# A change to a kernel

A Trainium2 kernel in raw Bass. Each change is traced through the code before it is run; then its result is given, and at the end why.

## The inputs

From the reference program:

~~~python
kernel_name = 'mk_flamingo_gated_d4_seqx_r8_4c2d30'
~~~

The reference program's inputs, by name, type and shape:

~~~text
x: float32 [16, 56, 256]
ctx_512: float32 [16, 1500, 64]
g_xattn: float32 [4]
g_ffn: float32 [4]
L0_xattn_Wq: float32 [256, 256]
L0_xattn_Wkv_expand: float32 [512, 64]
L0_xattn_Wout: float32 [256, 256]
L0_ffn_router_weight: float32 [64, 256]
L0_ffn_router_bias: float32 [64]
L0_ffn_expert_bias: float32 [64, 256]
L1_xattn_Wq: float32 [2048, 256]
L1_xattn_w_kc_q: float32 [16, 128, 192]
L1_xattn_w_kc_kv: float32 [16, 128, 64]
L1_xattn_W_qr: float32 [16, 192, 64]
L1_xattn_W_kr: float32 [16, 64, 64]
L1_xattn_Wo: float32 [256, 2048]
L1_ffn_w_gate: float32 [1024, 256]
L1_ffn_w_up: float32 [1024, 256]
L1_ffn_w_down: float32 [256, 1024]
L2_xattn_Wq: float32 [2048, 256]
L2_xattn_w_kc_q: float32 [16, 128, 192]
L2_xattn_w_kc_kv: float32 [16, 128, 64]
L2_xattn_W_qr: float32 [16, 192, 64]
L2_xattn_W_kr: float32 [16, 64, 64]
L2_xattn_Wo: float32 [256, 2048]
L2_ffn_SU_ug: float32 [256]
L2_ffn_SU_dp: float32 [1024]
L2_ffn_Wscale_ug: float32 [2048]
L2_ffn_Wscale_dp: float32 [256]
L2_ffn_W_up: float32 [1024, 256]
L2_ffn_W_gate: float32 [1024, 256]
L2_ffn_W_down: float32 [256, 1024]
L3_xattn_Wq: float32 [256, 256]
L3_xattn_Wkv_expand: float32 [512, 64]
L3_xattn_Wout: float32 [256, 256]
L3_ffn_router_w: float32 [8, 256]
L3_ffn_w_gate_up: float32 [8, 256, 1024]
L3_ffn_w_down: float32 [8, 512, 256]
L3_ffn_shared_gate_up: float32 [256, 1024]
L3_ffn_shared_down: float32 [512, 256]
~~~

## The kernel

This version passes the check below. Parts that the changes do not touch are left out, as marked.

~~~python
from contextlib import ExitStack
import numpy as np
import concourse.bass as bass
from concourse import mybir
F32 = mybir.dt.float32
F32R = mybir.dt.float32r
BF16 = mybir.dt.bfloat16
ACT = mybir.ActivationFunctionType
ALU = mybir.AluOpType
X = mybir.AxisListType.X
B, S, C = 16, 56, 256
T = B * S
TP = 2 * S
NT = T // TP
HALF = T // 2
CC = C // 128
LK, DC = 1500, 64
NH = 16
HP = NH // 2
HD = C // NH
SK = 64
KT, KP = 12, 125
DQ = 192
# ... lines 24 to 27 left out
FF = 1024
EPS = 1e-5
MASKED = -3.0e38
ROUND = 12582912.0
# ... lines 32 to 63 left out
    def __init__(self, eng, sem):
        self.eng, self.sem, self.n = eng, sem, 0
# ... lines 66 to 69 left out
class Arena:
    ROW = 8
    def __init__(self, nc, name, words):
        self.nc, self.name, self.words, self.made = nc, name, words, 0
        self.ctx = ExitStack()
        self.base = -(-nc.sbuf_base // 32) * 32
        self.ctx.enter_context(nc.sbuf_tensor(name, [128, words], F32))
        self.taken = []
    def place(self, name, shape, dt):
        words = -(-int(np.prod(shape[1:])) * mybir.dt.size(dt) // (4 * self.ROW)) * self.ROW
        at = 0
# ... lines 81 to 96 left out
class Alloc:
    def __init__(self, nc, ctx, stage, arena):
        self.nc, self.ctx, self.stage, self.arena = nc, ctx, stage, arena
    def sb(self, name, shape, dt=F32):
        if self.arena is None:
            return self.ctx.enter_context(self.nc.sbuf_tensor(f"{self.stage}_{name}", shape, dt))
        buffer, where = self.arena.place(f"{self.stage}_{name}", shape, dt)
        self.ctx.callback(self.arena.free, where)
        return buffer
    def ps(self, name, shape, dt=F32):
        return self.ctx.enter_context(self.nc.psum_tensor(f"{self.stage}_{name}", shape, dt))
    def sem(self, name):
        s = self.nc.alloc_semaphore(f"{self.stage}_{name}")
        USED.append(s)
        return s
class Weights:
    def __init__(self, nc, g, stage):
        self.ctx = ExitStack()
        self.a = Alloc(nc, self.ctx, stage, g.arena)
        self.loads, self.zeros, self.pads = [], [], []
        self.cleared = self.a.sem("cleared")
        self.padded = self.a.sem("padded")
        self.came = self.a.sem("came")
    def put(self, shape, *loads):
        buffer = self.a.sb("", shape)
        self.loads += [(buffer if part is None else part(buffer), src) for part, src in loads]
        return buffer
# ... lines 124 to 135 left out
    def load(self, sp):
        if self.zeros:
            sp.wait_ge(self.cleared, len(self.zeros))
        for dst, src in self.loads:
            sp.dma_start(dst, src).then_inc(self.came, 16)
# ... lines 141 to 144 left out
        self.loads, self.zeros, self.pads = [], [], []
# ... lines 146 to 152 left out
def keep_busy(pe, g, to, count):
    for _ in range(count):
        pe.matmul(to, g.ident[:, :], g.ident[:, :], start=True, stop=True)
class Norm:
    GROUPS = ((0, 5), (5, 6), (6, 7), (7, 8))
    def __init__(self, nc, a, g, turned=None, moments=False, split=None, name="ln"):
# ... lines 159 to 248 left out
        g, at = self.g, slice(t, t + 1)
# ... lines 250 to 267 left out
        done = a.sem("done")
# ... lines 269 to 298 left out
    w.wq = w.put([128, CC, C], (None, d[f"L{layer}_wq"].rearrange("(c p) n -> p c n", p=128)))
# ... lines 300 to 303 left out
def causal_attention(nc, g, d, layer, weights, ahead, later=None, loads=None):
    gate = g.gates[0:TP, layer:layer + 1]
    NP = B // 2
    with ExitStack() as ctx:
        a = Alloc(nc, ctx, f"xattn{layer}", g.arena)
        wq, wkv, wo, ctxT, causal, headmask = weights.wq, weights.wkv, weights.wo, weights.ctxT, weights.causal, weights.headmask
# ... lines 310 to 329 left out
        ps_t = a.ps("ps_t", [128, 2, 512])
        ps_o = a.ps("ps_o", [128, 512])
        ps_y = a.ps("ps_y", [128, 512])
# ... lines 333 to 345 left out
        x_done = a.sem("x_done")
# ... lines 347 to 350 left out
        with nc.Block() as block:
# ... lines 352 to 472 left out
            def _(act):
# ... lines 474 to 506 left out
                def take_output(p):
                    act.wait_ge(o_done, p + 1)
                    act.copy(oT[:, :, p * TP:(p + 1) * TP].rearrange("q c (e s) -> q c e s", e=2),
                             ps_o[:, 0:256].rearrange("q (c e s) -> q c e s", c=2, e=2)[:, :, :, 0:S]).then_inc(o_taken, 1)
# ... lines 511 to 556 left out
                def add(p):
                    dve.wait_ge(y_done, p + 1)
                    dve.scalar_tensor_tensor(out=g.x[:, p, :], in0=ps_y[0:TP, 0:C], scalar=gate, in1=g.x[:, p, :],
                                             op0=ALU.mult, op1=ALU.add).then_inc(x_done, 1)
                    take_moments(dve, g, p, x_done, p + 1, following.stats_done).then_inc(following.mv_ready, 1)
# ... lines 562 to 582 left out
def top8_ffn(nc, g, weights, later):
    E = 64
    gate = g.gates[0:TP, 4:5]
    with ExitStack() as ctx:
# ... lines 587 to 597 left out
        ps_t = a.ps("ps_t", [128, 2, 512])
        ps_y = a.ps("ps_y", [128, 2, 512])
# ... lines 600 to 611 left out
        x_done = a.sem("x_done")
# ... lines 613 to 677 left out
def wait_from(eng, sem, value):
    if not (isinstance(value, int) and value <= 0):
        eng.wait_ge(sem, value)
def latent_outputs(a, norm):
    return dict(ps=norm.turned, folded=a.sem("folded"), taken=a.sem("folded_taken"))
# ... lines 683 to 694 left out
class LatentFirst:
    THIRD = LK // 3
    MAX_ROWS = 32
    def __init__(self, nc, g, d, layer):
        self.d = d
        self.ctx = ExitStack()
        self.a = a = Alloc(nc, self.ctx, f"latent{layer}", g.arena)
        self.raw_came = [a.sem(f"raw_came{u}") for u in range(2)]
        self.rawT_came = [a.sem(f"rawT_came{u}") for u in range(2)]
        self.kA_came = [a.sem(f"kA_came{u}") for u in range(3)]
        self.tables, self.tablesT, self.filled, self.marked, self.roped, self.val_ready, self.product, self.keys_roped, self.high_ready, self.low_ready = (
            a.sem(n) for n in ("tables", "tablesT", "filled", "marked", "roped", "val_ready", "product", "keys_roped", "high_ready", "low_ready"))
# ... lines 707 to 716 left out
        self.val = [a.sb("val0", [KP, KT, DC + 1])]
# ... lines 718 to 729 left out
        for to, v, at, n in ((0, 0, 0, DC), (0, 1, DC // 2, DC // 2), (DC // 2, 1, 0, DC // 2)):
# ... lines 731 to 733 left out
        u, at = b % 3, b % 2 * DC
# ... lines 735 to 739 left out
    def load(self, sp):
        for b in range(2):
            self.load_columns(sp, b)
            sp.dma_start(self.ropeT[b * DC:b * DC + DC, :, :], self.d["rope_kT"].rearrange("(v p) n -> p v n", v=2)).then_inc(self.tablesT, 16)
        self.load_rows(sp, 0)
        sp.dma_start(self.rope[:, :, :, :], self.d["rope_k"].rearrange("v p (t e) -> p v t e", t=KT)).then_inc(self.tables, 16)
# ... lines 746 to 758 left out
        at, x = self.part(m), self.rawT[p % 2]
# ... lines 760 to 764 left out
        at, x = self.part(m), self.rawT[p % 2]
# ... lines 766 to 801 left out
    both = lambda name, n: [d[name].rearrange("r (j e i) -> r j e i", j=HP, e=2)[:, :, e, :] for e in range(2)]
    w.wqrT = w.put([128, HP, DQ], *((lambda v, e=e: v[64 * e:64 * e + 64, :, :], both("L1_wqrT", DQ)[e]) for e in range(2)))
    w.wkrT = w.put([128, HP, 2, DC], *((lambda v, e=e: v[64 * e:64 * e + 64, :, e, :], both("L1_wkrT", DC)[e]) for e in range(2)))
    w.zeros = [w.wkrT]
    w.wcqT = w.put([DQ // 2, 2, NH, HK], (None, d["L1_wcqT"].rearrange("i (u h k) -> i u h k", u=2, h=NH)))
    w.wq = w.put([128, NH, C], (None, d["L1_wq"].rearrange("k (h n) -> k h n", h=NH)))
# ... lines 808 to 811 left out
class PlainFold:
    IC = DQ // 2
    def __init__(self, a, w, js, ps_z, ps_y, ps_a):
        self.w, self.js, self.ps_z, self.ps_y, self.ps_a = w, js, ps_z, ps_y, ps_a
        self.steps = len(js) + 2
        self.z = a.sb("fold_z", [self.IC, 2, 2, 2, DC])
        self.y = a.sb("fold_y", [128, 2, 2, 2, DC])
        self.z_done, self.z_ready, self.y_done, self.y_ready, self.a_done, self.a_ready = (
            a.sem(f"fold_{n}") for n in ("z_done", "z_ready", "y_done", "y_ready", "a_done", "a_ready"))
# ... lines 821 to 875 left out
    def take_a(self, act, i):
        act.wait_ge(self.a_done, i + 1)
        src = self.ps_a[:, i % 2, :].rearrange("p (c e v n) -> p c e v n", c=CC, e=2, v=2)
# ... lines 879 to 881 left out
def queries_plain(nc, g, d, q, fold, w, first):
    with ExitStack() as ctx:
# ... lines 884 to 889 left out
        ps_y = a.ps("ps_y", [128, 2, 512])
        ps_q = a.ps("ps_q", [128, 2, 512])
        rest = PlainFold(a, w, range(HP // 2, HP), ps_z, ps_y, ps_q)
        q_done, q_taken = a.sem("q_done"), a.sem("q_taken")
        with nc.Block() as block:
# ... lines 895 to 923 left out
            def _(act):
# ... lines 925 to 930 left out
                for n in range(2 * HP):
                    j, h = n // 2, n % 2
                    act.wait_ge(q_done, n + 1)
                    act.copy(q[:, j, h * HALF:(h + 1) * HALF], ps_q[:, n % 2, 0:HALF]).then_inc(q_taken, 1)
                    if n == 3:
                        first.high_keys(act, 0)
# ... lines 937 to 953 stand in the diff
    NU = QUADS * 2 * 3
# ... lines 955 to 965 stand in the diff
        Gl = [nc.alloc_sbuf_tensor_at(f"q2_G_low{k}", [128, CC, 2, 4 * LO], F32R, offset=g.q_at + 4 * T * 2 * (k + 1)) for k in range(QUADS - 1)]
        Gl.append(a.sb("G_low", [128, CC, 2, 4 * LO], F32R))
        ps_g = a.ps("ps_g", [128, 2, 2, 512])
        ps_q = a.ps("ps_q", [128, 2, 2, 512])
        norm = Norm(nc, a, g, turned=ps_q[:, 1, :, :], moments=True, split=(xh, xl))
        with ExitStack() as folding:
            b = Alloc(nc, folding, "q2_out", g.arena)
# ... lines 973 to 1009 stand in the diff
                    for c in range(CC):
                        last = pe.matmul(ps_g[:, h // 2 % 2, h % 2, c * DQ:(c + 1) * DQ], wq[:, h, c * 128:(c + 1) * 128], wcq[:, h, :],
                                         start=True, stop=True)
                    last.then_inc(g_done, 1)
                pe.wait_ge(came_o, 48)
                out_weights_tensor(pe, f, wkv, wo)
# ... lines 1016 to 1022 stand in the diff
                    if n >= 2:
                        pe.wait_ge(u_scaled, 4 * (n - 1))
                    for v in range(2):
                        for c in range(CC):
                            at, x = (3 * k + t) * 128, slice(h * HALF, (h + 1) * HALF)
                            to, high, low = ps_g[:, n % 2, v, 0:HALF], G[:, c, v, at:at + 128], Gl[k][:, c, v, t * 128:(t + 1) * 128]
# ... lines 1029 to 1031 left out
                        last.then_inc(u_done, 1)
                def narrow(n):
                    k, group, t = n // 6, n // 3, n % 3
                    if t == 0 and group >= 2:
                        pe.wait_ge(q_taken, 2 * group - 2)
                    for v in range(2):
                        pe.wait_ge(u_ready, 2 * n + v + 1)
# ... lines 1039 to 1042 left out
                    last.then_inc(q_done, 1)
                for n in range(0, NU + 2, 2):
                    if n < NU:
                        wide(n)
                        wide(n + 1)
                    if n >= 2:
                        narrow(n - 2)
# ... lines 1050 to 1058 stand in the diff
                    act.copy(G[:, :, :, h * LO:(h + 1) * LO],
                             ps_g[:, h // 2 % 2, h % 2, 0:CC * DQ].rearrange("p (c v n) -> p c v n", c=CC, v=2)).then_inc(g_ready, 1)
                out_weights_scalar(act, f, fold)
                norm.scalar_tiles(act)
                for group in range(2 * QUADS):
# ... lines 1064 to 1066 left out
                    for bank in range(2):
                        act.wait_ge(q_done, 3 * group + 2 + bank)
                        act.copy(q[:, 2 * k + bank, h * HALF:(h + 1) * HALF], ps_q[:, group % 2, bank, 0:HALF]).then_inc(q_taken, 1)
# ... lines 1070 to 1111 left out
def latent_attention(nc, g, d, layer, q, n, magnitudes=None):
    ROUND = KT // 2
    AFTER = ((2, 2, 2, 2, 1, 1), (2, 2, 2, 2, 2, 1))
    G8 = NH * S
    GH = G8 // 2
    QTL = G8 // 128
# ... lines 1118 to 1128 stand in the diff
        n.rawT.append(a.sb("rawT1", [128, 2, LK]))
        n.kA.append(a.sb("kA2", [128, LK], F32R))
        n.kB.append(a.sb("kB2", [128, LK], F32R))
        n.raw.append(a.sb("raw1", [KP, KT, DC]))
        n.val.append(a.sb("val1", [KP, KT, DC + 1]))
        kA, kB, val = n.kA, n.kB, n.val
# ... lines 1135 to 1143 left out
        osb = a.sb("osb", [128, QTL, DC])
# ... lines 1145 to 1151 left out
        psW = a.ps("psW", [128, 3, 512])
        psS = a.ps("psS", [128, 2, 2, 512])
        psO = a.ps("psO", [128, 512])
        sums = psO[:, 0:QTL * (DC + 1)].rearrange("p (c n) -> p c n", n=DC + 1)
# ... lines 1156 to 1164 left out
        with nc.Block() as block:
# ... lines 1166 to 1239 left out
            def _(pe):
# ... lines 1241 to 1251 left out
                def scores(b, t):
# ... lines 1253 to 1259 left out
                    to, at = psS[0:KP, t % 2, :, :], slice(t * KP, (t + 1) * KP)
                    for h in range(2):
                        pe.matmul(to[:, h, 0:GH], kA[u][:, at], qA[u][:, h * GH:(h + 1) * GH], start=True, stop=False)
                        last = pe.matmul(to[:, h, 0:GH], kB[u][:, at], qB[b % 2][:, h * GH:(h + 1) * GH], start=False, stop=True)
                    last.then_inc(scores_done, 1)
                def attend(b, t):
                    pe.wait_ge(exp_done, b * KT + t + 1)
                    if t == 0:
                        pe.wait_ge(n.val_ready, b + 1)
# ... lines 1269 to 1283 stand in the diff
                for x in range(NX):
                    score_for_max(0, x, alone=True)
                turn_maxima(0)
                for b in range(B):
                    ahead = b + 1 < B
                    x = 0
                    for half in range(2):
                        for i in range(ROUND):
# ... lines 1292 to 1298 stand in the diff
                            attend(b, half * ROUND + i)
                            if i == 0 and half == 0 and b:
                                if ahead:
                                    pe.wait_ge(max_ready, (b + 1) * NX + x)
# ... lines 1303 to 1307 left out
            def _(act):
                def high_queries(b):
                    if b >= 2:
                        act.wait_ge(qA_came[(b - 2) % 3], 64 * set_turn(b - 2))
                        act.wait_ge(ql_ready, b - 1)
# ... lines 1313 to 1319 stand in the diff
                    act.activation(w[t % ROUND][:, :].rearrange("p (h n) -> p h n", h=2), psS[0:KP, t % 2, :, 0:GH], ACT.Exp).then_inc(exp_done, 1)
                high_queries(0)
                high_queries(1)
                for b in range(B):
# ... lines 1324 to 1334 left out
            def _(dve):
                def maximum(b, x, alone=False):
                    j, m = x // 3, x % 3
                    bank = (spare if alone and j % 2 else psW)[:, m, :]
                    dve.wait_ge(max_scores, b * NX + x + 1)
                    dve.tensor_reduce(bank[:, THIRD + j:THIRD + j + 1], bank[:, 0:THIRD], mybir.AxisListType.X, ALU.max).then_inc(max_ready, 1)
# ... lines 1341 to 1348 left out
                def take_maxima(b):
                    dve.wait_ge(max_turned, b + 1)
                    dve.wait_ge(cleared, 6)
                    dve.wait_ge(mask_came, 16)
                    wait_from(dve, scores_done, (b - 1) * KT)
                    dve.tensor_tensor(qB[b % 2][64:64 + MAX_ROWS, :].rearrange("p (c n) -> p c n", n=128),
                                      psW[0:MAX_ROWS, 0, 0:128].unsqueeze(1).to_broadcast([MAX_ROWS, QTL, 128]), mask[:, :, :], ALU.mult).then_inc(row_ready, 1)
                def normalise(b):
                    dve.wait_ge(av_done, (b + 1) * KT // 2)
                    dve.reciprocal(rec[:, :], sums[:, :, DC]).then_inc(rec_ready, 1)
# ... lines 1359 to 1367 stand in the diff
                    dve.tensor_reduce(lanes[(m + 1) % 2][:, 0:1] if m + 1 < PIECES else magnitudes, lanes[m % 2][:, :], X, ALU.add,
                                      apply_absolute_value=True).then_inc(lanes_summed, 1)
                if magnitudes is not None:
                    dve.memset(lanes[0][:, 0:1], 0.0).then_inc(lanes_summed, 1)
                dve.wait_ge(cleared, 6)
                for x in range(NX):
                    maximum(0, x, alone=True)
                maxima(0, alone=True)
                take_maxima(0)
                for b in range(B):
# ... lines 1378 to 1389 stand in the diff
                    if magnitudes is not None:
# ... lines 1391 to 1397 stand in the diff
        a = Alloc(nc, ctx, f"out{layer}", g.arena)
        ps = a.ps("ps", [128, 2, 512])
        ps_w = a.ps("ps_w", [128, 512])
        y_done, x_done, stats_done = a.sem("y_done"), a.sem("x_done"), a.sem("stats_done")
# ... lines 1402 to 1452 left out
    ahead = following(nc, g, d)
    latent_output(nc, g, layer, g.q, g.fold, ahead)
    return ahead
def butterflies(eng, step, v, w, done, levels=(4, 2, 1)):
    src, dst = v, w
    for h in levels:
        pick = lambda t, k: t.rearrange("p (a u h) n -> p u a h n", u=2, h=h)[:, k, :, :, :]
        step(eng.tensor_tensor(pick(dst, 0), pick(src, 0), pick(src, 1), ALU.add))
        last = eng.tensor_tensor(pick(dst, 1), pick(src, 0), pick(src, 1), ALU.subtract)
        if h != levels[-1]:
            step(last)
        src, dst = dst, src
    last.then_inc(done, 1)
class TernaryWeights(Weights):
    def __init__(self, nc, g, d):
# ... lines 1468 to 1476 left out
        self.wb = a.sb("wb", [128, 3, 2 * FF], BF16)
# ... lines 1478 to 1514 left out
def ternary_ffn(nc, g, w, ahead):
    NF = FF // 128
    NPX = NT // 2
    with ExitStack() as ctx:
        a = Alloc(nc, ctx, "ffn1", g.arena)
        had256, had128, wb, identb, ws, unround = w.had256, w.had128, w.wb, w.identb, w.ws, w.unround
        xs = a.sb("xs", [TP, NT, C])
        xq = a.sb("xq", [TP, NT, C], BF16)
        xqT = a.sb("xqT", [128, CC, T], BF16)
# ... lines 1524 to 1528 left out
        h = a.sb("h", [TP, 2, FF])
        h2 = a.sb("h2", [TP, 2, FF])
        hT = a.sb("hT", [128, NF, TP])
        ys = a.sb("ys", [TP, 2, FF])
        yq = a.sb("yq", [TP, FF], BF16)
        yqT = a.sb("yqT", [128, NF, TP], BF16)
# ... lines 1535 to 1546 stand in the diff
            @block.sync
            def _(sp):
                ahead.load(sp)
                ahead.wait(sp)
            @block.gpsimd
            def _(pool):
                ahead.clear(pool)
                step = Chain(pool, pool_chain)
                for t in range(NT):
                    pool.wait_ge(first_level, t + 1)
# ... lines 1557 to 1559 left out
            def _(pe):
                def rotate_rows(p):
                    if p == 3:
                        pe.wait_ge(x_taken, 2)
                    for t in (2 * p, 2 * p + 1):
                        for c in range(CC):
                            last = pe.matmul(rotated_rows[p][0:TP, (t % 2) * C:(t % 2 + 1) * C], g.xnT[:, c, t * TP:(t + 1) * TP], had256[:, c, :],
                                             start=(c == 0), stop=(c == CC - 1))
                    last.then_inc(xh_done, 1)
                def turn_rows(p):
                    pe.wait_ge(xq_ready, p + 1)
                    if p >= 1:
                        pe.wait_ge(xqT_ready, p)
                    tb = ps_t[:, 0, :].bitcast(BF16)
                    for t in (2 * p, 2 * p + 1):
                        for c in range(CC):
# ... lines 1576 to 1592 stand in the diff
                        pe.wait_ge(xqT_ready, NPX)
# ... lines 1594 to 1602 stand in the diff
                    last.then_inc(h_turned, 1)
# ... lines 1604 to 1609 stand in the diff
                    for k in range(NF):
                        last = pe.matmul(rotated_h(t)[0:TP, k // 4, (k % 4) * 128:(k % 4 + 1) * 128], hT[:, k, :], had128[:, :],
                                         start=True, stop=True)
# ... lines 1613 to 1653 stand in the diff
                    turn_quantised(t)
                    down(t)
            @block.scalar
            def _(act):
                def round_rows(p):
                    at = slice(2 * p, 2 * p + 2)
                    act.wait_ge(x_taken, 2 * p + 2)
                    act.activation(xq[:, at, :], xs[:, at, :], ACT.Identity, bias=unround[0:TP, 0:1]).then_inc(xq_ready, 1)
                def take_rows(p):
                    act.wait_ge(xq_turned, p + 1)
# ... lines 1664 to 1670 stand in the diff
                    act.activation(h[:, t % 2, :].rearrange("p (n m) -> p n m", n=2), ps_gu[0:TP, 0:2, :], ACT.Silu,
                                   scale=su[:, 0, t:t + 1]).then_inc(silu_done, 1)
                def take_h(t):
                    act.wait_ge(h_turned, t + 1)
                    if t >= 1:
                        act.wait_ge(y_done, t)
                    act.copy(hT[:, :, :].rearrange("p (u k) n -> p u (k n)", u=2), turned_h(t)[:, :, 0:4 * TP]).then_inc(hT_ready, 1)
                def round_quantised(t):
                    act.wait_ge(y_taken, t + 1)
                    if t >= 1:
                        act.wait_ge(yq_turned, t)
                    act.activation(yq[:, :], ys[:, t % 2, :], ACT.Identity, bias=unround[0:TP, 0:1]).then_inc(yq_ready, 1)
                def take_quantised(t):
                    act.wait_ge(yq_turned, t + 1)
                    if t >= 1:
                        act.wait_ge(o_done, t)
                    act.copy(yqT[:, :, :].rearrange("p k n -> p (k n)"), ps_t[:, 0, :].bitcast(BF16)[:, 0:NF * TP]).then_inc(yqT_ready, 1)
                round_rows(0)
                take_rows(0)
                round_rows(1)
                silu(0)
# ... lines 1692 to 1708 stand in the diff
                    round_quantised(t)
                    take_quantised(t)
            @block.vector
            def _(dve):
                step = Chain(dve, chain)
                def rows(p):
                    at = slice(2 * p, 2 * p + 2)
                    dve.wait_ge(xh_done, p + 1)
                    bank = rotated_rows[p][0:TP, :]
# ... lines 1718 to 1720 left out
                    for t in (2 * p, 2 * p + 1):
                        dve.tensor_scalar(xs[:, t, :], bank[:, (t % 2) * C:(t % 2 + 1) * C], rx[:, t:t + 1], ROUND,
                                          ALU.mult, ALU.add).then_inc(x_taken, 1)
                    dve.tensor_scalar(su[:, 1, at], sx[:, at], 1.0 / 16.0, ws[0:TP, 1:2], ALU.mult, ALU.mult)
                    dve.tensor_scalar(su[:, 0, at], sx[:, at], 1.0 / 16.0, ws[0:TP, 0:1], ALU.mult, ALU.mult).then_inc(su_ready, 1)
# ... lines 1726 to 1731 stand in the diff
                    dve.wait_ge(product_done, t + 1)
                    if t >= 2:
                        dve.wait_ge(h_turned, t - 1)
                    v, z = (y[:, u, :].rearrange("p (k n) -> p k n", n=128) for y in (h, h2))
                    butterflies(dve, step, v, z, first_level, (4,))
                def quantise(t):
                    at, u, bank = slice(t, t + 1), t % 2, rotated_h(t)[0:TP, :, :]
                    dve.wait_ge(y_done, t + 1)
                    step(dve.tensor_reduce(r2[:, at], bank, mybir.AxisListType.XY, ALU.max, apply_absolute_value=True))
                    step(dve.tensor_scalar(s2[:, at], r2[:, at], 1.0 / 127.0, 32.0 * 1e-5 / 127.0, ALU.mult, ALU.max))
                    step(dve.reciprocal(r2[:, at], s2[:, at]))
                    if t >= 2:
                        dve.wait_ge(yq_ready, t - 1)
                    dve.tensor_scalar(ys[:, u, :].rearrange("p (a n) -> p a n", a=2), bank, r2[:, at], ROUND,
                                      ALU.mult, ALU.add).then_inc(y_taken, 1)
                    step(dve.tensor_scalar(s2[:, at], s2[:, at], 1.0 / 32.0, ws[0:TP, 2:3], ALU.mult, ALU.mult))
                def add(t):
                    dve.wait_ge(o_done, t + 1)
                    dve.scalar_tensor_tensor(out=g.x[:, t, :], in0=ps_t[0:TP, 1, 0:C], scalar=s2[:, t:t + 1], in1=g.x[:, t, :],
                                             op0=ALU.mult, op1=ALU.add).then_inc(x_done, 1)
                for p in range(NPX):
# ... lines 1753 to 1764 stand in the diff
                add(NT - 1)
class HadamardWeights(Weights):
    def __init__(self, nc, g, d):
        Weights.__init__(self, nc, g, "ffn2_w")
        chunks = lambda v: v.rearrange("(c p) n -> p c n", p=128)
        self.had256 = self.put([128, CC, C], (None, chunks(d["had256"])))
# ... lines 1771 to 1824 left out
        (wd_ready, fold_done, fold_ready, xr_done, x_high, x_low, u_done, g_done, s_ready, h_ready, y_done, x_done, pool_chain) = (
            a.sem(n) for n in ("wd_ready", "fold_done", "fold_ready", "xr_done", "x_high_ready", "x_low_ready",
                               "u_done", "g_done", "s_ready", "h_ready", "y_done", "x_done", "pool_chain"))
# ... lines 1828 to 1922 left out
    w.before = w.put([TP, TP], (None, d["before"]))
# ... lines 1924 to 1933 left out
def experts_ffn(nc, g, d, weights, out):
    F4 = F3 // 128
    gate = g.gates[0:TP, 7:8]
    with ExitStack() as ctx:
        a = Alloc(nc, ctx, "ffn3", g.arena)
        rw, later, before, numbers, wsgu, wsdn = weights.rw, weights.later, weights.before, weights.numbers, weights.wsgu, weights.wsdn
# ... lines 1940 to 1958 left out
        inner = a.sb("inner", [128, 2, F3])
# ... lines 1960 to 1963 left out
        ps_t = a.ps("ps_t", [128, 2, 512])
# ... lines 1965 to 1977 left out
        with nc.Block() as block:
# ... lines 1979 to 2009 left out
            def _(pe):
# ... lines 2011 to 2059 left out
                def down(j, expert):
                    pe.wait_ge(innerT_ready, j + 1)
                    if j >= 2:
                        pe.wait_ge(y_ready, j - 1)
                    for k in range(F4):
                        w = wdn[:, bass.ds(expert, 1), k, :].rearrange("p e n -> p (e n)")
                        last = pe.matmul(ps_d[:, j % 2, 0:C], innerT[:, j % 2, k, :], w, start=(k == 0), stop=(k == F4 - 1))
                    last.then_inc(down_done, 1)
# ... lines 2068 to 2194 left out
def program(nc, d, out):
    USED.clear()
    with ExitStack() as ctx:
# ... lines 2198 to 2204 left out
        g.ident = a.sb("ident", [128, 128])
# ... lines 2206 to 2210 left out
        with ExitStack() as latent:
# ... lines 2212 to 2220 left out
            w.ctx.close()
            w = ahead
            top8_ffn(nc, g, w, later)
# ... lines 2224 to 2231 stand in the diff
            hadamard_ffn(nc, g, w, ahead)
            clear_semaphores(nc)
            w.ctx.close()
            first, kept = g.arena.base, list(ahead.a.arena.taken)
            g.arena.ctx.close()
        w, w.a.arena = ahead, g.arena
        g.arena = Arena(nc, "arena3", LAST_WORDS)
        g.arena.keep(first, kept)
        w.settled()
        ahead = experts_weights(nc, g, d)
        causal_attention(nc, g, d, 3, w, ahead, Nothing, loads=lambda sp: load_experts(g, d, sp))
# ... lines 2243 to 2248 left out
def layouts(i):
# ... lines 2250 to 2262 left out
    for n in (1, 2):
# ... lines 2264 to 2268 left out
        wqrT = w["W_qr"].transpose(2, 0, 1)
# ... lines 2270 to 2297 left out
~~~

## The check

Each version is built for the chip and then run in the instruction-level simulator with its race detector on. The run must end, and the outputs must be finite and agree with the reference within bounds. A version can fail by a data race, a semaphore race, a deadlock, NaN or inf, wrong values, a read of memory that it has not written, or a refusal by the build. The simulator fills memory that was never written with NaN and refuses most reads of bytes that still belong to an earlier tile. The race detector takes semaphore waits and drains, with what follows from them, as order. Queue order serves between TensorE's matmuls and transposes, except in the row-tile case below; on another engine it does not order a compute instruction's write after an earlier compute instruction's read, whatever the distance. It also counts as data races, when nothing orders them, two engines on one PSUM bank and 32-partition quadrant, reads included; two matmuls from different row tiles of one tiling mode into one bank and quadrant; and two Pool instructions in which different Q7 cores both read or both write the same 16 partitions, the cores being counted from each operand's start partition. A wait on an engine's compute instruction covers its earlier compute instructions. Most reads of SBUF or PSUM bytes last written under another tensor's name are refused, padding included.

## Change 1, to the kernel above

~~~diff
--- before.py
+++ after.py
@@ -937,17 +937,50 @@
             @block.vector
             def _(dve):
                 norm.vector(dve)
-def roped_weights(nc, g, d):
-    w = Weights(nc, g, "q2_w")
-    wqr = d["L2_wqrT"].rearrange("r (v j e i) -> r v j e i", v=2, j=HP, e=2)
-    wkr = d["L2_wkrT"].rearrange("r (j e n) -> r j e n", j=HP, e=2)
-    w.wqrT = w.put([128, 2, HP, 2, DQ // 2], *((lambda b, e=e, v=v: b[64 * e:64 * e + 64, v, :, e, :], wqr[:, v, :, e, :])
-                                               for e in range(2) for v in range(2)))
-    w.wkrT = w.put([128, HP, 2, DC], *((lambda b, e=e: b[64 * e:64 * e + 64, :, e, :], wkr[:, :, e, :]) for e in range(2)))
-    w.zeros = [w.wqrT, w.wkrT]
-    w.wcq = w.put([128, NH, DQ], (None, d["L2_wcq"].rearrange("k (h i) -> k h i", h=NH)))
-    w.wq = w.put([128, NH, C], (None, d["L2_wq"].rearrange("k (h n) -> k h n", h=NH)))
-    return w
+class RopedWeights(Weights):
+    def __init__(self, nc, g, d):
+        Weights.__init__(self, nc, g, "q2_w")
+        wqr = d["L2_wqrT"].rearrange("r (v j e i) -> r v j e i", v=2, j=HP, e=2)
+        wkr = d["L2_wkrT"].rearrange("r (j e n) -> r j e n", j=HP, e=2)
+        self.kept = ExitStack()
+        self.z = Alloc(nc, self.kept, "q2", g.arena).sb("z", [128, 3 * (NH // 4), 2, 2, DC])
+        self.wcq = self.put([128, NH, DQ], (None, d["L2_wcq"].rearrange("k (h i) -> k h i", h=NH)))
+        self.wq = self.put([128, NH, C], (None, d["L2_wq"].rearrange("k (h n) -> k h n", h=NH)))
+        self.small = ExitStack()
+        a = Alloc(nc, self.small, "q2_small", g.arena)
+        self.wqrT, self.wkrT = a.sb("wqrT", [128, 2, HP, 2, DQ // 2]), a.sb("wkrT", [128, HP, 2, DC])
+        self.small_loads = [(self.wqrT[64 * e:64 * e + 64, v, :, e, :], wqr[:, v, :, e, :]) for e in range(2) for v in range(2)]
+        self.small_loads += [(self.wkrT[64 * e:64 * e + 64, :, e, :], wkr[:, :, e, :]) for e in range(2)]
+        self.zeros = [self.wqrT, self.wkrT]
+        self.small_came, self.z_done, self.z_ready = self.a.sem("small_came"), self.a.sem("z_done"), self.a.sem("z_ready")
+    def load(self, sp):
+        sp.wait_ge(self.cleared, len(self.zeros))
+        for dst, src in self.small_loads:
+            sp.dma_start(dst, src).then_inc(self.small_came, 16)
+        Weights.load(self, sp)
+    def fold_banks(self, bank):
+        self.bank = bank
+    def fold_tensor(self, pe, n):
+        k, t = n // 3, n % 3
+        flat = lambda v, e: self.wqrT[:, v, :, :, :].rearrange("p j e i -> p (j e i)")[:, e]
+        if n == 0:
+            pe.wait_ge(self.small_came, 16 * len(self.small_loads))
+        if n >= 2:
+            pe.wait_ge(self.z_ready, n - 1)
+        for v in range(2):
+            to = self.bank[n % 2][:, v * 128:(v + 1) * 128]
+            if t == 1:
+                for r in range(2):
+                    last = pe.matmul(to[64 * r:64 * r + 64, :], flat(v, slice(n * 128 + 64 * r, n * 128 + 64 * r + 64)),
+                                     self.wkrT[:, 2 * k + r, :, :], start=True, stop=True, tile_position=(0, 64 * r))
+            else:
+                last = pe.matmul(to, flat(v, slice(n * 128, n * 128 + 128)), self.wkrT[:, 2 * k + t // 2, :, :], start=True, stop=True)
+        last.then_inc(self.z_done, 1)
+    def fold_scalar(self, act, n):
+        act.wait_ge(self.z_done, n + 1)
+        act.copy(self.z[:, n, :, :, :].rearrange("p v e n -> p (v e n)"), self.bank[n % 2][:, 0:256]).then_inc(self.z_ready, 1)
+    def folded(self, pe):
+        pe.wait_ge(self.z_ready, 3 * (NH // 4))
 def queries_roped(nc, g, d, q, fold, w, first):
     LO = DQ // 2
     QUADS = NH // 4
@@ -955,11 +988,10 @@
     BUF = 3
     with ExitStack() as ctx:
         a = Alloc(nc, ctx, "q2", g.arena)
-        wqrT, wkrT, wcq, wq = w.wqrT, w.wkrT, w.wcq, w.wq
+        wcq, wq, z = w.wcq, w.wq, w.z
         rope = a.sb("rope", [128, 4, 3, S])
         came_o = a.sem("came_o")
         G = a.sb("G", [128, CC, 2, NH * LO], F32R)
-        z = a.sb("z", [128, 3 * QUADS, 2, 2, DC])
         ur = a.sb("u_roped", [128, BUF, 4, HALF])
         xh = nc.alloc_sbuf_tensor_at("q2_x_high", [128, CC, T], F32R, offset=g.xnT_at)
         xl = a.sb("x_low", [128, CC, T], F32R)
@@ -973,37 +1005,23 @@
             wkv = b.sb("wkv", [128, NH, DC])
             wo = b.sb("wo", [128, NH, C])
         w.ctx.close()
+        ctx.callback(w.kept.close)
         first.place()
         f = latent_outputs(a, norm)
-        z_done, z_ready, g_done, g_ready, g_low, u_done, u_scaled, u_ready, q_done, q_taken = (
-            a.sem(n) for n in ("z_done", "z_ready", "g_done", "g_ready", "g_low", "u_done", "u_scaled", "u_ready", "q_done", "q_taken"))
-        flat = lambda v, e: wqrT[:, v, :, :, :].rearrange("p j e i -> p (j e i)")[:, e]
+        g_done, g_ready, g_low, u_done, u_scaled, u_ready, q_done, q_taken = (
+            a.sem(n) for n in ("g_done", "g_ready", "g_low", "u_done", "u_scaled", "u_ready", "q_done", "q_taken"))
         with nc.Block() as block:
             @block.sync
             def _(sp):
                 sp.dma_start(wkv[:, :, :], d["L2_wkv"].rearrange("k (h n) -> k h n", h=NH)).then_inc(came_o, 16)
                 sp.dma_start(wo[:, :, :], d["L2_wo"].rearrange("k (h n) -> k h n", h=NH)).then_inc(came_o, 16)
                 sp.dma_start(rope[:, :, :, :], d["rope_q"]).then_inc(came_o, 16)
-                sp.wait_ge(z_done, 3 * QUADS)
                 sp.wait_ge(g_done, NH)
                 sp.wait_ge(f["folded"], HP)
                 first.load(sp)
                 first.store(sp)
             @block.tensor
             def _(pe):
-                for n in range(3 * QUADS):
-                    k, t = n // 3, n % 3
-                    if n >= 2:
-                        pe.wait_ge(z_ready, n - 1)
-                    for v in range(2):
-                        to = ps_q[:, 0, n % 2, v * 128:(v + 1) * 128]
-                        if t == 1:
-                            for r in range(2):
-                                last = pe.matmul(to[64 * r:64 * r + 64, :], flat(v, slice(n * 128 + 64 * r, n * 128 + 64 * r + 64)),
-                                                 wkrT[:, 2 * k + r, :, :], start=True, stop=True, tile_position=(0, 64 * r))
-                        else:
-                            last = pe.matmul(to, flat(v, slice(n * 128, n * 128 + 128)), wkrT[:, 2 * k + t // 2, :, :], start=True, stop=True)
-                    last.then_inc(z_done, 1)
                 for h in range(NH):
                     if h >= 4:
                         pe.wait_ge(g_low, h - 3)
@@ -1016,7 +1034,6 @@
                 pe.wait_ge(f["taken"], HP)
                 norm.tensor(pe)
                 pe.wait_ge(norm.low_ready, NT)
-                pe.wait_ge(z_ready, 3 * QUADS)
                 pe.wait_ge(g_low, NH)
                 def wide(n):
                     k, h, t = n // 6, n // 3 % 2, n % 3
@@ -1050,9 +1067,6 @@
                         narrow(n - 1)
             @block.scalar
             def _(act):
-                for n in range(3 * QUADS):
-                    act.wait_ge(z_done, n + 1)
-                    act.copy(z[:, n, :, :, :].rearrange("p v e n -> p (v e n)"), ps_q[:, 0, n % 2, 0:256]).then_inc(z_ready, 1)
                 norm.root(act)
                 for h in range(NH):
                     act.wait_ge(g_done, h + 1)
@@ -1118,11 +1132,9 @@
     NX = 3 * QTL
     THIRD, MAX_ROWS = n.THIRD, n.MAX_ROWS
     NPAIR = B // 2
-    HALVES = [[], []]
-    for c in range(QTL):
-        for r, many in ((0, 128),) if c != 3 else ((0, 64), (64, 64)):
-            e = (c * 128 + r) // GH
-            HALVES[e].append((c * 128 + r - e * GH, c, r, many))
+    LAST = QTL - 1
+    def queries_of(c, r):
+        return (c % 2 * GH + (c // 2 * 128 + r)) if c < LAST else r // 64 * GH + LAST * 64
     with ExitStack() as ctx:
         a = Alloc(nc, ctx, f"latent{layer}", g.arena)
         ctx.callback(n.ctx.close)
@@ -1269,15 +1281,17 @@
                         wait_from(pe, o_ready, b)
                     for c in range(QTL):
                         for r in range(0, 128, 64):
-                            last = pe.matmul(sums[r:r + 64, c, :], w[t % ROUND][:, c * 128 + r:c * 128 + r + 64], val[b % 2][:, t, :],
+                            last = pe.matmul(sums[r:r + 64, c, :], w[t % ROUND][:, queries_of(c, r):queries_of(c, r) + 64], val[b % 2][:, t, :],
                                              start=(t == 0 and c == 0), stop=(t == KT - 1), tile_position=(0, r), skip_group_check=True)
                     if t % 2:
                         last.then_inc(av_done, 1)
                 def turn_output(b):
                     pe.wait_ge(o_ready, b + 1)
+                    for c in range(0, LAST, 2):
+                        pe.transpose(psW[:, 0, c * 64:c * 64 + 128], osb[:, c:c + 2, :].rearrange("p c n -> p (c n)"), g.ident[:, :])
                     for e in range(2):
-                        for at, c, r, many in HALVES[e]:
-                            last = pe.transpose(psW[0:DC, e, at:at + many], osb[r:r + many, c, :], g.ident[r:r + many, r:r + many])
+                        last = pe.matmul(psW[e * 64:e * 64 + 64, 0, LAST * 64:GH], osb[:, LAST, :], g.ident[:, e * 64:e * 64 + 64],
+                                         start=True, stop=True, tile_position=(0, e * 64))
                     last.then_inc(out_turned, 1)
                 keep_busy(pe, g, psO[:, 0:128], 18)
                 pe.wait_ge(cleared, 6)
@@ -1292,7 +1306,7 @@
                             scores(b, half * ROUND + i)
                             for _ in range(AFTER[half][i] if ahead else 0):
                                 if x == sum(AFTER[0]):
-                                    wait_from(pe, out_taken, 2 * b)
+                                    wait_from(pe, out_taken, b)
                                 score_for_max(b + 1, x)
                                 x += 1
                         for i in range(ROUND):
@@ -1313,7 +1327,7 @@
                     act.copy(qh[b % 2][:, :].rearrange("p (j s) -> p j s", s=S), q[:, :, b * S:(b + 1) * S]).then_inc(qh_ready, 1)
                 def take_output(b):
                     act.wait_ge(out_turned, b + 1)
-                    act.copy(q[0:64, :, b * S:(b + 1) * S], psW[0:DC, 0, 0:GH].rearrange("p (j s) -> p j s", s=S)).then_inc(out_taken, 1)
+                    act.copy(q[:, :, b * S:(b + 1) * S], psW[:, 0, 0:GH].rearrange("p (j s) -> p j s", s=S)).then_inc(out_taken, 1)
                 def exp(b, t):
                     act.wait_ge(scores_done, b * KT + t + 1)
                     wait_from(act, av_done, (b * KT + t - ROUND) // 2 + 1)
@@ -1359,9 +1373,6 @@
                     dve.wait_ge(rec_ready, b + 1)
                     wait_from(dve, out_turned, b)
                     dve.tensor_tensor(osb[:, :, :], sums[:, :, 0:DC], rec[:, :].unsqueeze(2).to_broadcast([128, QTL, DC]), ALU.mult).then_inc(o_ready, 1)
-                def take_output(b):
-                    dve.wait_ge(out_turned, b + 1)
-                    dve.tensor_copy(q[64:128, :, b * S:(b + 1) * S], psW[0:DC, 1, 0:GH].rearrange("p (j s) -> p j s", s=S)).then_inc(out_taken, 1)
                 def sum_magnitudes(m):
                     dve.wait_ge(lanes_came[m % 2], 16 * (m // 2 + 1))
                     dve.wait_ge(lanes_summed, m + 1)
@@ -1378,12 +1389,8 @@
                     ahead = b + 1 < B
                     if b:
                         normalise(b - 1)
-                    for x in range(sum(AFTER[0]) if ahead else 0):
-                        maximum(b + 1, x)
-                    if b:
-                        take_output(b - 1)
                     if ahead:
-                        for x in range(sum(AFTER[0]), NX):
+                        for x in range(NX):
                             maximum(b + 1, x)
                         maxima(b + 1)
                         take_maxima(b + 1)
@@ -1391,7 +1398,6 @@
                         sum_magnitudes(2 * b)
                         sum_magnitudes(2 * b + 1)
                 normalise(B - 1)
-                take_output(B - 1)
 def latent_output(nc, g, layer, q, fold, ahead):
     gate = g.gates[0:TP, layer:layer + 1]
     with ExitStack() as ctx:
@@ -1535,12 +1541,13 @@
         ps_gu = a.ps("ps_gu", [128, 4, 512])
         ps_t = a.ps("ps_t", [128, 2, 512])
         ps_y = a.ps("ps_y", [128, 2, 512])
-        (xh_done, x_taken, xq_ready, xq_turned, xqT_ready, su_ready, gu_done, silu_done, product_done, first_level, h_ready,
+        (xh_done, x_taken, xq_ready, xq_turned, xqT_ready, su_ready, gate_done, up_done, silu_done, product_done, first_level, h_ready,
          h_turned, hT_ready, y_done, y_taken, yq_ready, yq_turned, yqT_ready, o_done, x_done, pool_chain, chain) = (
-            a.sem(n) for n in ("xh_done", "x_taken", "xq_ready", "xq_turned", "xqT_ready", "su_ready", "gu_done", "silu_done",
+            a.sem(n) for n in ("xh_done", "x_taken", "xq_ready", "xq_turned", "xqT_ready", "su_ready", "gate_done", "up_done", "silu_done",
                                "product_done", "first_level", "h_ready", "h_turned", "hT_ready", "y_done", "y_taken", "yq_ready",
                                "yq_turned", "yqT_ready", "o_done", "x_done", "pool_chain", "dve_chain"))
         rotated_rows = (ps_y[:, 0, :], ps_y[:, 1, :], ps_t[:, 1, :], ps_y[:, 0, :])
+        ahead.fold_banks((ps_y[:, 0, :], ps_y[:, 1, :]))
         turned_h = lambda t: ps_t if t < NT - 1 else ps_gu[:, 2:4, :]
         rotated_h = lambda t: ps_y if t < NT - 1 else ps_gu[:, 0:2, :]
         with nc.Block() as block:
@@ -1576,17 +1583,20 @@
                             last = pe.transpose(tb[:, (c * 2 + t % 2) * TP:(c * 2 + t % 2 + 1) * TP], xq[:, t, c * 128:(c + 1) * 128],
                                                 identb[0:TP, 0:TP])
                     last.then_inc(xq_turned, 1)
-                def inner(t):
+                def inner(t, m, done):
                     pe.wait_ge(xqT_ready, t // 2 + 1)
                     if t >= 1:
                         pe.wait_ge(product_done, t)
-                    for m in range(2):
-                        for n in range(2):
-                            for c in range(CC):
-                                last = pe.matmul(ps_gu[0:TP, 2 * m + n, :], xqT[:, c, t * TP:(t + 1) * TP],
-                                                 wb[:, m, c * FF + n * 512:c * FF + n * 512 + 512],
-                                                 start=(c == 0), stop=(c == CC - 1))
-                    last.then_inc(gu_done, 1)
+                    for n in range(2):
+                        for c in range(CC):
+                            last = pe.matmul(ps_gu[0:TP, 2 * m + n, :], xqT[:, c, t * TP:(t + 1) * TP],
+                                             wb[:, m, c * FF + n * 512:c * FF + n * 512 + 512],
+                                             start=(c == 0), stop=(c == CC - 1))
+                    last.then_inc(done, 1)
+                def gate_part(t):
+                    inner(t, 0, gate_done)
+                def up_part(t):
+                    inner(t, 1, up_done)
                 def turn_h(t):
                     pe.wait_ge(h_ready, t + 1)
                     if t == 0:
@@ -1594,9 +1604,9 @@
                         pe.wait_ge(x_taken, 6)
                     if t == NT - 1:
                         pe.wait_ge(product_done, NT)
-                    elif t >= 2:
-                        pe.wait_ge(yqT_ready, t - 1)
-                        pe.wait_ge(x_done, t - 1)
+                    elif t >= 3:
+                        pe.wait_ge(yqT_ready, t - 2)
+                        pe.wait_ge(x_done, t - 2)
                     for k in range(NF):
                         last = pe.transpose(turned_h(t)[:, k // 4, (k % 4) * TP:(k % 4 + 1) * TP], h2[:, t % 2, k * 128:(k + 1) * 128],
                                             g.ident[0:TP, 0:TP])
@@ -1604,6 +1614,7 @@
                 def rotate(t):
                     if t == 0:
                         pe.wait_ge(x_taken, NT)
+                        ahead.folded(pe)
                     elif t < NT - 1:
                         pe.wait_ge(y_taken, t)
                     pe.wait_ge(hT_ready, t + 1)
@@ -1613,41 +1624,52 @@
                     last.then_inc(y_done, 1)
                 def turn_quantised(t):
                     pe.wait_ge(hT_ready, min(t + 2, NT - 1))
-                    if t >= NT - 2:
+                    if t >= NT - 3:
                         pe.wait_ge(yqT_ready, t)
-                        keep_busy(pe, g, ps_t[:, 0, 0:128], 12)
+                    if t == NT - 1:
+                        keep_busy(pe, g, ps_t[:, 0, 0:128], 6)
                     pe.wait_ge(yq_ready, t + 1)
                     tb = ps_t[:, 0, :].bitcast(BF16)
                     for k in range(NF):
                         last = pe.transpose(tb[:, k * TP:(k + 1) * TP], yq[:, k * 128:(k + 1) * 128], identb[0:TP, 0:TP])
                     last.then_inc(yq_turned, 1)
                 def down(t):
-                    if t >= NT - 2:
+                    if t >= NT - 3:
                         pe.wait_ge(x_done, t)
+                    else:
+                        pe.wait_ge(hT_ready, t + 3)
                     pe.wait_ge(yqT_ready, t + 1)
                     for k in range(NF):
                         last = pe.matmul(ps_t[0:TP, 1, 0:C], yqT[:, k, :], wb[:, 2, k * C:(k + 1) * C],
                                          start=(k == 0), stop=(k == NF - 1))
                     last.then_inc(o_done, 1)
-                for p in range(NPX):
+                for p in range(NPX - 1):
                     rotate_rows(p)
                 turn_rows(0)
-                inner(0)
+                gate_part(0)
+                up_part(0)
+                rotate_rows(NPX - 1)
                 turn_rows(1)
                 turn_rows(2)
-                inner(1)
+                for n in range(0, 6):
+                    ahead.fold_tensor(pe, n)
+                gate_part(1)
+                up_part(1)
                 turn_rows(3)
-                for i in range(2, NT):
-                    inner(i)
+                for n in range(6, 3 * (NH // 4)):
+                    ahead.fold_tensor(pe, n)
+                for i in range(2, NT + 1):
+                    if i < NT:
+                        gate_part(i)
                     turn_h(i - 2)
+                    if i < NT:
+                        up_part(i)
+                    if i >= 4:
+                        down(i - 4)
                     rotate(i - 2)
                     if i >= 3:
                         turn_quantised(i - 3)
-                        down(i - 3)
-                turn_h(NT - 2)
-                rotate(NT - 2)
                 turn_h(NT - 1)
-                turn_quantised(NT - 3)
                 down(NT - 3)
                 rotate(NT - 1)
                 for t in (NT - 2, NT - 1):
@@ -1664,7 +1686,7 @@
                     act.copy(xqT[:, :, 2 * p * TP:(2 * p + 2) * TP],
                              ps_t[:, 0, :].bitcast(BF16)[:, 0:4 * TP].rearrange("p (c n) -> p c n", c=CC)).then_inc(xqT_ready, 1)
                 def silu(t):
-                    act.wait_ge(gu_done, t + 1)
+                    act.wait_ge(gate_done, t + 1)
                     act.wait_ge(su_ready, t // 2 + 1)
                     if t >= 2:
                         act.wait_ge(h_ready, t - 1)
@@ -1692,17 +1714,23 @@
                 take_rows(1)
                 round_rows(2)
                 take_rows(2)
+                for n in range(0, 4):
+                    ahead.fold_scalar(act, n)
+                round_rows(3)
+                for n in range(4, 6):
+                    ahead.fold_scalar(act, n)
                 silu(1)
-                round_rows(3)
                 take_rows(3)
-                for i in range(2, NT):
-                    silu(i)
+                for n in range(6, 3 * (NH // 4)):
+                    ahead.fold_scalar(act, n)
+                for i in range(2, NT + 1):
+                    if i >= 4:
+                        take_quantised(i - 4)
+                    if i < NT:
+                        silu(i)
                     take_h(i - 2)
                     if i >= 3:
                         round_quantised(i - 3)
-                        take_quantised(i - 3)
-                take_h(NT - 2)
-                round_quantised(NT - 3)
                 take_quantised(NT - 3)
                 take_h(NT - 1)
                 for t in (NT - 2, NT - 1):
@@ -1726,6 +1754,7 @@
                 def product(t):
                     u = t % 2
                     dve.wait_ge(silu_done, t + 1)
+                    dve.wait_ge(up_done, t + 1)
                     dve.scalar_tensor_tensor(out=h[:, u, :].rearrange("p (n m) -> p n m", n=2), in0=ps_gu[0:TP, 2:4, :],
                                              scalar=su[:, 1, t:t + 1], in1=h[:, u, :].rearrange("p (n m) -> p n m", n=2),
                                              op0=ALU.mult, op1=ALU.mult).then_inc(product_done, 1)
@@ -1753,12 +1782,12 @@
                     rows(p)
                 product(0)
                 product(1)
-                for i in range(2, NT):
-                    product(i)
+                for i in range(2, NT + 1):
+                    if i < NT:
+                        product(i)
+                    if i >= 4:
+                        add(i - 4)
                     quantise(i - 2)
-                    if i >= 3:
-                        add(i - 3)
-                quantise(NT - 2)
                 add(NT - 3)
                 quantise(NT - 1)
                 add(NT - 2)
@@ -2224,8 +2253,9 @@
             w.ctx.close()
             w = latent_layer(nc, g, d, 1, queries_plain, later, TernaryWeights, magnitudes=g.magnitudes[:, :])
             clear_semaphores(nc)
-            ahead = roped_weights(nc, g, d)
+            ahead = RopedWeights(nc, g, d)
             ternary_ffn(nc, g, w, ahead)
+            ahead.small.close()
             w.ctx.close()
             w = latent_layer(nc, g, d, 2, queries_roped, ahead, HadamardWeights)
             ahead = causal_weights(nc, g, d, 3)
~~~

### Trace

1. Hunks in order.
 - `RopedWeights`: `z` is kept separately, `wqrT`/`wkrT` are in a `small` stack, with semaphores `small_came`, `z_done`, `z_ready` and methods `fold_tensor`/`fold_scalar`/`folded`.
 - `queries_roped`: takes `z` from `w`; the fold loops on PE and ACT and their waits go, and `w.kept.close` is registered.
 - `latent_attention`: `queries_of` replaces `HALVES`; `turn_output` writes only `psW` bank 0 on 128 partitions; ACT alone does `take_output`; `out_taken` counts 1 per batch.
 - `ternary_ffn`: `gu_done` splits into `gate_done`/`up_done`; fold banks are `ps_y` 0 and 1; `turn_h`, `turn_quantised`, `down` get new waits; the PE, ACT and DVE loops are reordered.
 - `program`: builds `RopedWeights` and closes `small` after the block.

2. `RopedWeights` loads. `small_loads` has 4 + 2 = 6 entries, so the full count is 96, and `fold_tensor` at n = 0 waits for `16 * len(self.small_loads)` = 96. SP waits `cleared` >= 2 before these DMAs, so memset, DMA and PE read are chained. `flat` spans 8·2·96 = 1536 columns; n = 11 reads 1408..1535. In bounds. `z` is [128,12,2,2,64]; each copy moves 256 values. The extra life of `z` is 12288 bytes per partition; the arena size is left out, so no total can be formed.

3. `queries_roped`. Does the removal of the `z_ready` wait leave `z` unordered? ACT writes `z` in the ternary block under the same tensor, and PE there already waits for 12 in `ahead.folded(pe)` at `rotate(0)`, so all copies are complete inside that block. Does SP overwrite a weight still in use through `first.load`? `sp.wait_ge(g_done, NH)` covers the last reads of `wcq` and `wq`; `wqrT` and `wkrT` were last read in the previous block. Closed.

4. `latent_attention` mapping. QTL = 896/128 = 7, LAST = 6, GH = 448. c = 0, r = 64 gives 64; c = 5, r = 64 gives 448 + 256 + 64 = 768; c = 6 gives 384 and 832. All 896 queries are covered once. The transpose of `osb[:, c:c+2, :]` puts the even chunk on partitions 0..63 and the odd one on 64..127, at columns c·64 = (c//2)·128, the matching query columns. The last chunk goes through two matmuls with K = 128, M = 64 onto partitions 0 and 64, columns 384..447. One row tile, so PE order serves. Values match the old layout of `q`.

5. `latent_attention` order. At b = 1, ten maxima of batch 2 are finished before `turn_output(0)` by `max_ready`. PE then waits `out_taken` >= b before the eleventh score, so bank 0 is read by ACT alone in between; DVE's next maximum needs that later score. At b = B-1 there are no maxima, and `o_ready` from `normalise` follows `take_maxima` on DVE. The maxima stay in columns 500..506, beyond 448. Closed on the printed lines.

6. Ternary front part, NT = 8, NPX = 4. `rotated_rows = (ps_y[:, 0, :], ps_y[:, 1, :], ps_t[:, 1, :], ps_y[:, 0, :])`, so pair 3 sits in `ps_y` bank 0. The new PE order is `rotate_rows(0..2)`, `turn_rows(0)`, gate and up of 0, `rotate_rows(3)`, `turn_rows(1)`, `turn_rows(2)`, then `ahead.fold_tensor(pe, 0)`. The fold writes `self.bank[0]`, also `ps_y` bank 0, columns 0..255, all partitions. Has DVE finished reading pair 3 there?
 - DVE `rows(3)` reads columns 0..511 of that bank on partitions 0..111 and raises `x_taken` to 7 and 8.
 - `rotate_rows(3)` itself waits only `x_taken` >= 2, for pair 0.
 - `turn_rows(1)` and `turn_rows(2)` wait `xq_ready` 2, 3 and `xqT_ready` 1, 2. ACT raises `xq_ready` to 3 in `round_rows(2)` after `act.wait_ge(x_taken, 2 * p + 2)` = 6. `xqT_ready` 2 comes from `take_rows(1)`, still earlier.
 - `fold_tensor(0)` waits only `small_came` >= 96, from SP and Pool, not DVE; the `z_ready` wait begins at n = 2.
 So PE knows at most `x_taken` = 6 when it overwrites the bank. The wait `pe.wait_ge(x_taken, NT)` stands in `rotate(0)`, after all twelve folds. Nothing orders DVE's reads in `rows(3)` against the fold's write. The Trainium skill's PSUM page states that a TensorE write and a VectorE read on one bank and quadrant collide; here the very bytes are shared.

7. Fold 1 uses `ps_y` bank 1, pair 1, read by `x_taken` 4; ordered. Folds 2 to 11 follow `z_ready`. ACT does folds 0..3, `round_rows(3)`, folds 4 and 5, `silu(1)`, `take_rows(3)`, then 6..11; PE asks for `z_ready` 4 at n = 5 and for `xq_ready` 4 after it. No cycle there.

8. Steady loop, `ps_t` bank 0. At i = 3 PE does `turn_quantised(0)` into bank 0, which ACT reads in `take_quantised(0)` at the start of its i = 4. At PE's i = 4, `gate_part(4)` needs `product_done` 4, which rests on `silu(3)`, an ACT instruction before `take_quantised(0)`. `turn_h(2)` then writes `ps_t` banks 0 and 1 after `h_ready` 3 only, since the new condition is `elif t >= 3`. Does `h_ready` imply the read? It comes through DVE product 2 and Pool, not through ACT's copy. `yqT_ready` 1 is not waited. At t = 3 the wait is `yqT_ready` >= 1 while `turn_quantised(1)` was the last writer and needs 2. A second unordered pair, repeated in later trips. The bank 1 side is right: `down(t-3)` was the last writer and `x_done` >= t-2 covers its read.

9. Deadlock check. `down(i-4)` waits `hT_ready` i-1, given by `take_h(i-2)` after the earlier `turn_h(i-2)`. DVE `add(i-4)` needs `o_done` i-3, which PE gives before `rotate(i-2)`, the input of `quantise(i-2)`. At i = 8 `down(4)` needs `hT_ready` 7 from `take_h(6)`; `turn_quantised(5)` needs `yqT_ready` 5 from the same trip. The tail `down(5)` needs `x_done` 5 from `add(4)` and `yqT_ready` 6 from ACT's tail. All are reachable, so the run does not stop before the races.

10. Weighing. Layouts, counts and the latent change hold. The first fault met is fold 0 overwriting `ps_y` bank 0 while DVE's `rows(3)` is unordered; it is absent from the wait graph on any schedule. The later `turn_h` overwrite of `ps_t` bank 0 is the same kind. Wrong values could follow, but the detector should report a data race first.

Verdict before the run: it fails with a data race (chance of passing: 4 in 100).

### Result

The version failed with a data race.

~~~text
PsumBankConflict: PSUM bank conflict (core 0): PE WRITE(ffn1_ps_y) and the earlier DVE READ(ffn1_ps_y) both use PSUM bank 6, partitions 0-31, and nothing orders them: the earlier instruction is DVE instruction #686 and engine PE is only synchronized with DVE instructions through #679.
Prior Instruction I-9943 : DVE TensorScalarPtr out=[dt.float32@ffn1_xs_97_9152_set+1792:[[2048, 112], [1, 256]]] in=[dt.float32@ffn1_ps_y_set+256:[[1024, 112], [1, 256]], dt.float32@ffn1_rx_101_9156_set+7:[[8, 112], [1, 1]], 12582912] op0=AluOpType.mult reverse0=False op1=AluOpType.add reverse1=False apply_transpose=False is_tensor_scalar_addr=False is_scalar_tensor_tensor=False is_tensor_tensor_scan=False negate_second_output=False  update:S[ffn1_x_taken]++1
Current Instruction I-9295 :  PE Matmult wait:S[q2_w_small_came]>=96 out=[dt.float32@ffn1_ps_y_set:[[1024, 128], [1, 128]]] in=[dt.float32@q2_small_wkrT_96_9151_set:[[1024, 128], [1, 128]], dt.float32@q2_small_wqrT_95_9150_set:[[3072, 128], [1, 128]]] start_tensor_calc=True stop_tensor_calc=True tile_size=(128, 128) tile_position=(0, 0) 
~~~

## Trying a fix

Step 6 found the reported fault: PE I-9295, `fold_tensor(0)`, has only `q2_w_small_came` >= 96 and knows DVE to #679, while #686 in `rows(3)` still reads `ffn1_ps_y`, bank 6. PE needs `x_taken` 8 first. Step 8's `ps_t` overwrite needs `yqT_ready` `t - 1` from t = 2.

~~~diff
--- before.py
+++ after.py
@@ -1605,7 +1605,7 @@
                     if t == NT - 1:
                         pe.wait_ge(product_done, NT)
-                    elif t >= 3:
-                        pe.wait_ge(yqT_ready, t - 2)
-                        pe.wait_ge(x_done, t - 2)
+                    elif t >= 2:
+                        pe.wait_ge(yqT_ready, t - 1)
+                        wait_from(pe, x_done, t - 2)
                     for k in range(NF):
                         last = pe.transpose(turned_h(t)[:, k // 4, (k % 4) * TP:(k % 4 + 1) * TP], h2[:, t % 2, k * 128:(k + 1) * 128],
@@ -1652,4 +1652,5 @@
                 turn_rows(1)
                 turn_rows(2)
+                pe.wait_ge(x_taken, NT)
                 for n in range(0, 6):
                     ahead.fold_tensor(pe, n)
~~~

`rows(3)` needs `rotate_rows(3)`, which PE issues before the new `x_taken` wait, so no cycle forms. `turn_h(t)` now waits for `take_quantised(t - 2)`; its inputs, `turn_quantised(t - 2)` and `down(t - 3)`, stand in the previous PE trip, so that wait is reachable too. No memory is added. The risk left is a hidden fault in the arena placement or in left-out lines of the latent layers. Chance of passing: 83 in 100.

The patched version passed the check.

The run confirms that both added waits are reachable and that no race or wrong value remains in the simulator; the patched version was not run on a chip. The patch cures the reported fault. It gives up any overlap of folds 0 to 5 with DVE's `rows(3)`, since the `z_ready` counts up to 4 that these folds need come from ACT before `round_rows(3)`, and leaves the wait for `x_taken` in `rotate(0)` redundant. The `turn_h` hunk was not run alone, so its need rests on the printed lines and not on a run.

## Why change 1 failed

The deciding rule is the checker's: two engines on one PSUM bank and quadrant need an order, even on different bytes. Before the change no fold ran here, and the next reuse of the bank, `rotate(0)`, stood behind `pe.wait_ge(x_taken, NT)`. The Trainium skill's PSUM page says that a TensorE write meeting a VectorE read there raises an error and mostly corrupts the read. A chip has no order here either and would be harmed when the two overlap; not run.

The trace in hindsight. The trace reached the real cause, and step 6 decided it. Its remark that the very bytes are shared fits the t = 6 reads, columns 0 to 255. The reported t = 7 read starts at column 256, while fold 0 writes columns 0 to 255, so that pair shares only the bank and quadrant.

Step 8's second fault holds on the printed lines. The patched version removes it by waiting for `yqT_ready` >= t - 1 from t = 2, as the code before the change did. No run showed that fault alone. The pass supports step 9's finding of no deadlock and the latent-attention checks of steps 4 and 5, whose lines it keeps.

To carry over. When work for a later stage is inserted and borrows a PSUM bank, list the last accesses to that bank and quadrant by other engines at the new position, and check that the writer's waits, directly or through another engine, cover them. A wait kept at the old reuse point comes too late.
